# A change to a kernel

A Trainium2 kernel in raw Bass. Each change is traced through the code before it is run; then its result is given, and at the end why.

## The inputs

From the reference program:

~~~python
kernel_name = 'mk_adaln_ffn_d1_seqx_r2_3c370b'
_drawn_inputs = setup_inputs
def setup_inputs(seed: int=0):
    np.random.seed(seed)
    _w = jnp.asarray
    def _rec_inputs():
        import jax
        import jax.numpy as jnp
        _rk = jax.random.key(seed)
        x = -0.0003929 + 0.9999 * jax.random.normal(jax.random.fold_in(_rk, 1), (128, 128, 512), jnp.float32)
        _lenS = 128 - jax.random.randint(jax.random.fold_in(_rk, 7), (128,), 0, max(1, 128 // 4) + 1, jnp.int32)
        _lenS2 = 128 - jax.random.randint(jax.random.fold_in(_rk, 8), (128,), 0, max(1, 128 // 4) + 1, jnp.int32)
        itok_B_0_63 = jax.random.randint(jax.random.fold_in(_rk, 11), (128,), 0, 64, jnp.int32)
        return (x, itok_B_0_63)
    x, itok_B_0_63 = _rec_inputs()
    def _L0_cond_setup():
        import jax, jax.numpy as jnp
        import numpy as np
        NUM_CATEGORIES = 64
        INPUT_DIM = 512
        HIDDEN_DIM = 512
        B = 128
        S = 64
        key = jax.random.key(seed)
        kx, kc, kw = jax.random.split(key, 3)
        x = jax.random.normal(kx, (B, S, INPUT_DIM), dtype=jnp.float32)
        cat_ids = jax.random.randint(kc, (B,), 0, NUM_CATEGORIES, dtype=jnp.int32)
        W = 0.02 * jax.random.normal(kw, (NUM_CATEGORIES, INPUT_DIM, HIDDEN_DIM), dtype=jnp.float32)
        b = jnp.zeros((NUM_CATEGORIES, HIDDEN_DIM), dtype=jnp.float32)
        return {'x': x, 'cat_ids': cat_ids, 'W': W, 'b': b}
    _L0_cond_all = _L0_cond_setup()
    _L0_cond_in = {k: v for k, v in _L0_cond_all.items() if k in ('W', 'b')}
    del _L0_cond_all
    def _L0_ffn_setup():
        import jax, jax.numpy as jnp
        import numpy as np
        EPS = 1e-08
        key = jax.random.key(seed)
        kx, kw = jax.random.split(key)
        x = jax.random.normal(kx, (8, 2048, 512), dtype=jnp.float32)
        weight = jax.random.normal(kw, (512, 512), dtype=jnp.float32) * (1.0 / np.sqrt(512))
        return {'x': x, 'weight': weight}
    _L0_ffn_all = _L0_ffn_setup()
    _L0_ffn_in = {k: v for k, v in _L0_ffn_all.items() if k in ('weight',)}
    del _L0_ffn_all
    return {'x': x, 'itok_B_0_63': itok_B_0_63, 'L0_cond_W': _L0_cond_in['W'], 'L0_cond_b': _L0_cond_in['b'], 'L0_ffn_weight': _L0_ffn_in['weight']}
def setup_inputs(seed=0):
    import zlib
    import numpy as np
    out = dict(_drawn_inputs(seed))
    spreads = {'L0_cond_b': (0.0, 0.1)}
    factors = {}
    for name, (base, spread) in spreads.items():
        noise = np.random.default_rng([zlib.crc32(name.encode()), seed]).standard_normal(out[name].shape)
        drawn = base * np.exp(spread * noise) if base else spread * noise
        out[name] = jnp.asarray(drawn.astype(out[name].dtype))
    for name, factor in factors.items():
        out[name] = (out[name] * factor).astype(out[name].dtype)
    return out
~~~

## The kernel

This version passes the check below.

~~~python
import concourse.bass as bass
from concourse import mybir
from contextlib import ExitStack
F32 = mybir.dt.float32
F32R = mybir.dt.float32r
BF16 = mybir.dt.bfloat16
I32 = mybir.dt.int32
ALU = mybir.AluOpType
ACT = mybir.ActivationFunctionType
AX = mybir.AxisListType
P = 128
EPS = 1e-8
LEVELS = 127.0
ROUNDER = 1.5 * 2.0**23
NEW, W_OFFSET, BIAS_OFFSET, CATEGORY, COLUMNS = 0, 1, 2, 3, 4
def adaln_ffn(nc, x, itok, cond_w, cond_b, ffn_w, out):
    B, S, D = x.shape
    C, _, H = cond_w.shape
    O = ffn_w.shape[0]
    assert B == P and S == P and ffn_w.shape[1] == H and O == D
    KD, KH, KO = D // P, H // P, O // P
    U = 8
    W_RING, BIAS_RING, XT_RING, OUT_RING, Q_RING, PS_RING, STAT_RING = 4, 8, 4, 4, 2, 2, 4
    W_AHEAD, X_AHEAD, MM2_BEHIND = 3, 2, 2
    BUSY = (0, 11, 0)
    W_FREE = KD * H
    QUARTER = W_FREE // 4
    ACT_COLUMNS = W_FREE // 2
    POOL_COLUMNS = W_FREE // 2
    ctx = ExitStack()
    with ctx:
        def sb(name, shape, dt=F32):
            return ctx.enter_context(nc.sbuf_tensor("sb_" + name, shape, dt))
        def sem(name):
            return ctx.enter_context(nc.semaphore(name))
        w_raw = sb("w_raw", [P, W_RING * W_FREE])
        w_hi = sb("w_hi", [P, W_RING * W_FREE], F32R)
        w_lo = sb("w_lo", [P, W_RING * W_FREE], F32R)
        bias = sb("bias", [P, BIAS_RING * H])
        x_in = sb("x_in", [P, U, D])
        xT_hi = sb("xT_hi", [P, XT_RING, D], F32R)
        xT_lo = sb("xT_lo", [P, XT_RING, D], F32R)
        a_rounded = sb("a_rounded", [P, Q_RING, H])
        a_int = sb("a_int", [P, Q_RING, H], BF16)
        aT = sb("aT", [P, Q_RING, H], BF16)
        y_out = sb("y_out", [P, OUT_RING, O])
        absmax = sb("absmax", [P, STAT_RING])
        a_step = sb("a_step", [P, STAT_RING])
        a_inv = sb("a_inv", [P, STAT_RING])
        y_scale = sb("y_scale", [P, STAT_RING])
        ident = sb("ident", [P, P])
        ident_bf = sb("ident_bf", [P, P], BF16)
        ones = sb("ones", [P, P])
        rounder = sb("rounder", [P, 1])
        free_index = sb("free_index", [P, P])
        part_index = sb("part_index", [P, 1])
        cat_row_i = sb("cat_row_i", [P, B], I32)
        cat_col_i = sb("cat_col_i", [P, 1], I32)
        cat_row = sb("cat_row", [P, B])
        cat_col = sb("cat_col", [P, 1])
        key_row = sb("key_row", [P, B])
        key_col = sb("key_col", [P, 1])
        key_below = sb("key_below", [P, B])
        cat_below = sb("cat_below", [P, B])
        first_ids = sb("first_ids", [1, 3], I32)
        n_below = sb("n_below", [P, 1])
        rank = sb("rank", [P, 1])
        is_first = sb("is_first", [P, 1], BF16)
        later_cat = sb("later_cat", [P, B], BF16)
        place = sb("place", [P, B], BF16)
        cat_col_bf = sb("cat_col_bf", [P, 1], BF16)
        part_index_bf = sb("part_index_bf", [P, 1], BF16)
        n_cats_below = sb("n_cats_below", [P, 1], I32)
        slots = sb("slots", [P, 2], I32)
        w_offset_col = sb("w_offset_col", [P, 1], BF16)
        bias_offset_col = sb("bias_offset_col", [P, 1], BF16)
        table = sb("table", [1, B, COLUMNS], I32)
        element_table = sb("element_table", [1, B], I32)
        ffn_abs = sb("ffn_abs", [P, KO * H], BF16)
        ffn_raw = sb("ffn_raw", [P, KO, H])
        ffn_sum = sb("ffn_sum", [P, 1])
        w_scale = sb("w_scale", [P, 1])
        w_inv = sb("w_inv", [P, 1])
        ffn_plus = sb("ffn_plus", [P, KO, H], BF16)
        ffn_minus = sb("ffn_minus", [P, KO, H], BF16)
        ffn_tern = sb("ffn_tern", [P, KO, H], BF16)
        ffnT = sb("ffnT", [P, KH, O], BF16)
        marks = sb("marks", [P, 8])
        def ps(name, dt=F32):
            return ctx.enter_context(nc.psum_tensor("ps_" + name, [P, 512], dt))
        xT_ps = [ps(f"xT{n}") for n in range(PS_RING)]
        cond_ps = [ps(f"cond{n}") for n in range(PS_RING)]
        y_ps = [ps(f"y{n}") for n in range(PS_RING)]
        aT_ps = [ctx.enter_context(nc.psum_tensor(f"ps_aT{n}", [P, 1024], BF16)) for n in range(PS_RING)]
        cat_row_loaded = sem("cat_row_loaded")
        cat_col_loaded = sem("cat_col_loaded")
        ffn_loaded = sem("ffn_loaded")
        x_loaded = [sem(f"x_loaded{n}") for n in range(U)]
        w_loaded = [sem(f"w_loaded{n}") for n in range(U)]
        stored = [sem(f"stored{n}") for n in range(OUT_RING)]
        consts_done = sem("consts_done")
        start_dve = sem("start_dve")
        first_there = sem("first_there")
        placed = sem("placed")
        offsets_there = sem("offsets_there")
        ffn_summed = sem("ffn_summed")
        ffn_ternary = sem("ffn_ternary")
        table_done = sem("table_done")
        elements_done = sem("elements_done")
        counts_mm_done = sem("counts_mm_done")
        elements_mm_done = sem("elements_mm_done")
        table_mm_done = sem("table_mm_done")
        ffn_sum_mm_done = sem("ffn_sum_mm_done")
        ffn_T_done = sem("ffn_T_done")
        ffn_T_moved = sem("ffn_T_moved")
        ffn_T_moved_dve = sem("ffn_T_moved_dve")
        banks_opened = sem("banks_opened")
        start_hi_done = sem("start_hi_done")
        start_lo_done = sem("start_lo_done")
        pool_w_done = sem("pool_w_done")
        xT_done = sem("xT_done")
        x_hi_done = sem("x_hi_done")
        dve_hi_done = sem("dve_hi_done")
        x_lo_done = sem("x_lo_done")
        bias_seeded = sem("bias_seeded")
        cond_mm_done = sem("cond_mm_done")
        absmax_done = sem("absmax_done")
        a_step_done = sem("a_step_done")
        a_inv_done = sem("a_inv_done")
        y_scale_done = sem("y_scale_done")
        a_rounded_done = sem("a_rounded_done")
        a_taken = sem("a_taken")
        a_int_done = sem("a_int_done")
        aT_done = sem("aT_done")
        aT_moved = sem("aT_moved")
        y_mm_done = sem("y_mm_done")
        y_done = sem("y_done")
        cond_w_v = cond_w.rearrange("c (k p) h -> c p k h", p=P)
        block = ctx.enter_context(nc.Block())
        def row_of(eng, step, first, n):
            _, values = nc.values_load_multi_w_load_instructions(
                table[0:1, bass.ds(step, 1), first:first + n].rearrange("a s c -> a (s c)"),
                engines=[eng.engine], skip_runtime_bounds_check_because=
                "the table's entries are clamped or ranks among 128 when it is computed")
            return values
        def bounded(eng, value, most):
            return nc.s_assert_within(value, 0, most, skip_runtime_bounds_check_because=
                                      "the table's entries are clamped categories, ranks and slots")
        def element_of(eng, step):
            _, (element,) = nc.values_load_multi_w_load_instructions(
                element_table[0:1, bass.ds(step, 1)], engines=[eng.engine],
                skip_runtime_bounds_check_because="the elements of the table are ranks among 128")
            return bounded(eng, element, B - 1)
        def w_slot(eng, step):
            new, offset = row_of(eng, step, NEW, 2)
            return bounded(eng, new, 1), bounded(eng, offset, (W_RING - 1) * W_FREE)
        def over_steps(eng, body):
            for u in range(U):
                body(0, u, True, False)
            with eng.Fori(1, B // U - 1) as group:
                r0 = eng.snap(group * U)
                for u in range(U):
                    body(r0, u, False, False)
            for u in range(U):
                body(B - U, u, False, True)
        @block.sync
        def _(sp):
            sp.dma_start(cat_row_i[:, :], itok.rearrange("(a b) -> a b", a=1).to_broadcast([P, B])).then_inc(cat_row_loaded, 16)
            sp.dma_start(cat_col_i[:, :], itok.rearrange("(p a) -> p a", a=1)).then_inc(cat_col_loaded, 16)
            sp.dma_start(ffn_raw[:, :, :], ffn_w.rearrange("(k p) h -> p k h", p=P)).then_inc(ffn_loaded, 16)
            def store(step, u):
                element = element_of(sp, step)
                sp.dma_start(out[bass.ds(element, 1), :, :].rearrange("a s o -> (a s) o"),
                             y_out[:, u % OUT_RING, :]).then_inc(stored[u % OUT_RING], 16)
            def load_x(element, u):
                sp.dma_start(x_in[:, u, :],
                             x[bass.ds(element, 1), :, :].rearrange("a s d -> (a s) d")).then_inc(x_loaded[u], 16)
            def load_w(category, w_offset, bias_offset, u):
                sp.dma_start(
                    w_raw[:, bass.ds(w_offset, W_FREE)].rearrange("p (k h) -> p k h", k=KD),
                    cond_w_v[bass.ds(category, 1), :, :, :].rearrange("c p k h -> (c p) k h"),
                ).then_inc(w_loaded[u], 16)
                sp.dma_start(bias[:, bass.ds(bias_offset, H)],
                             cond_b[bass.ds(category, 1), :].to_broadcast([P, H])).then_inc(w_loaded[u], 16)
            sp.wait_ge(first_there, 1)
            _, (category, _, element) = nc.values_load_multi_w_load_instructions(
                first_ids[0:1, 0:3], engines=[sp.engine], skip_runtime_bounds_check_because=
                "a clamped category, and an element among 128")
            load_x(bounded(sp, element, B - 1), 0)
            load_w(bounded(sp, category, C - 1), 0, 0, 0)
            sp.wait_ge(elements_done, 1)
            for step in (1, 2):
                load_x(element_of(sp, step), step)
            sp.wait_ge(table_done, 1)
            def body(r0, u, first, last):
                r = r0 + u
                if not first:
                    sp.wait_ge(y_done, r - (U - 1))
                    store(r - U, u)
                if first and u == 0:
                    return
                new, w_offset, bias_offset, category = row_of(sp, r, NEW, 4)
                new = bounded(sp, new, 1)
                w_offset = bounded(sp, w_offset, (W_RING - 1) * W_FREE)
                bias_offset = bounded(sp, bias_offset, (BIAS_RING - 1) * H)
                category = bounded(sp, category, C - 1)
                with sp.If(new > 0):
                    if first and u >= W_RING:
                        if u - W_RING < W_AHEAD:
                            sp.wait_ge(start_lo_done, u - W_RING + KD - 1)
                            sp.wait_ge(pool_w_done, u - W_RING + 1)
                        else:
                            sp.wait_ge(absmax_done, u - W_RING - W_AHEAD + 2)
                    if not first or u - W_RING >= W_AHEAD:
                        sp.wait_ge(a_int_done, r - W_RING - W_AHEAD + 2)
                    load_w(category, w_offset, bias_offset, u)
                with sp.Else():
                    sp.sem_inc(w_loaded[u], 32)
                if not first or u >= 3:
                    load_x(element_of(sp, r), u)
            over_steps(sp, body)
            for u in range(U):
                sp.wait_ge(y_done, B - U + u + 1)
                store(B - U + u, u)
            for n in range(OUT_RING):
                sp.wait_ge(stored[n], 16 * (B // OUT_RING))
        @block.gpsimd
        def _(pool):
            pool.memset(ident[:, :], 1.0).then_inc(consts_done, 1)
            pool.memset(ones[:, :], 1.0).then_inc(consts_done, 1)
            pool.memset(rounder[:, :], ROUNDER).then_inc(consts_done, 1)
            pool.iota(free_index[:, :], [[1, P]], base=0, channel_multiplier=0,
                      allow_small_or_imprecise_dtypes=True).then_inc(consts_done, 1)
            pool.iota(part_index[:, :], [[1, 1]], base=0, channel_multiplier=1,
                      allow_small_or_imprecise_dtypes=True).then_inc(consts_done, 1)
            pool.wait_ge(consts_done, 5)
            pool.affine_select(out=ident[:, :], in_=ident[:, :], compare_op=ALU.is_equal, fill=0.0,
                               base=0, pattern=[[-1, P]], channel_multiplier=1).then_inc(consts_done, 1)
            def w_low(offset, n=POOL_COLUMNS):
                return pool.tensor_tensor(w_lo[:, bass.ds(offset, n)], w_raw[:, bass.ds(offset, n)],
                                          w_hi[:, bass.ds(offset, n)].bitcast(F32), ALU.subtract)
            pool.wait_ge(start_hi_done, KD)
            w_low((KD - 1) * H, H).then_inc(pool_w_done, 1)
            pool.wait_ge(table_done, 1)
            for step in (1, 2):
                new, offset = w_slot(pool, step)
                with pool.If(new > 0):
                    pool.wait_ge(start_hi_done, KD + step)
                    w_low(offset)
                pool.memset(marks[:, step:step + 1], 0.0).then_inc(pool_w_done, 1)
            def body(r0, u, first, last):
                r = r0 + u
                pool.wait_ge(a_rounded_done, r + 1)
                pool.sem_inc(a_taken, 1)
                pool.tensor_scalar(a_int[:, u % Q_RING, :], a_rounded[:, u % Q_RING, :],
                                   -ROUNDER, 1.0, ALU.add, ALU.mult).then_inc(a_int_done, 1)
                if not last or u + W_AHEAD < U:
                    new, offset = w_slot(pool, r + W_AHEAD)
                    with pool.If(new > 0):
                        pool.wait_ge(x_hi_done, r + X_AHEAD + 1)
                        w_low(offset)
            over_steps(pool, body)
        @block.scalar
        def _(act):
            def w_high(offset, n=W_FREE):
                return act.activation(w_hi[:, bass.ds(offset, n)], w_raw[:, bass.ds(offset, n)], ACT.Copy)
            def x_high(step, u):
                act.wait_ge(xT_done, step + 1)
                act.activation(xT_hi[:, u % XT_RING, :], xT_ps[u % PS_RING][:, :], ACT.Copy).then_inc(x_hi_done, 1)
            def bias_slot(step):
                (bias_offset,) = row_of(act, step, BIAS_OFFSET, 1)
                return bounded(act, bias_offset, (BIAS_RING - 1) * H)
            def seed(bias_offset, u):
                act.activation(cond_ps[u % PS_RING][:, :], bias[:, bass.ds(bias_offset, H)],
                               ACT.Copy).then_inc(bias_seeded, 1)
            act.wait_ge(consts_done, 3)
            act.activation(marks[:, 1:2], rounder[:, :], ACT.Abs)
            act.wait_ge(elements_mm_done, 1)
            act.activation(element_table[:, :], y_ps[1][0:1, 0:B], ACT.Copy).then_inc(elements_done, 1)
            act.wait_ge(ffn_loaded, 16)
            act.activation(ffn_abs[:, :], ffn_raw[:, :, :].rearrange("p k h -> p (k h)"), ACT.Abs,
                           accum_out=ffn_sum[:, 0:1]).then_inc(ffn_summed, 1)
            x_high(0, 0)
            act.wait_ge(w_loaded[0], 32)
            w_high(0, H).then_inc(start_hi_done, 1)
            act.wait_ge(banks_opened, PS_RING)
            seed(0, 0)
            for k in range(1, KD):
                w_high(k * H, H).then_inc(start_hi_done, 1)
            x_high(1, 1)
            act.wait_ge(table_done, 1)
            def start_high(step):
                new, offset = w_slot(act, step)
                with act.If(new > 0):
                    act.wait_ge(w_loaded[step], 32)
                    w_high(offset)
                act.activation(marks[:, 2 + step:3 + step], rounder[:, :], ACT.Copy).then_inc(start_hi_done, 1)
            start_high(1)
            bias_offset = bias_slot(1)
            act.wait_ge(w_loaded[1], 32)
            seed(bias_offset, 1)
            half = KH // PS_RING
            act.wait_ge(ffn_T_done, 1)
            act.activation(ffnT[:, 0:half, :].rearrange("p k o -> p (k o)"), aT_ps[0][:, 0:half * O],
                           ACT.Copy).then_inc(ffn_T_moved, 1)
            start_high(2)
            def body(r0, u, first, last):
                r = r0 + u
                if not last or u + PS_RING < U:
                    bias_offset = bias_slot(r + PS_RING)
                if not last or u + W_AHEAD < U:
                    new, offset = w_slot(act, r + W_AHEAD)
                    n = (u + W_AHEAD) % U
                    with act.If(new > 0):
                        act.wait_ge(w_loaded[n], (r + W_AHEAD - n) * (32 // U) + 32)
                        if not first or u:
                            act.wait_ge(cond_mm_done, r)
                        w_high(offset, ACT_COLUMNS)
                if not last or u + X_AHEAD < U:
                    if not first or u >= XT_RING - X_AHEAD:
                        act.wait_ge(cond_mm_done, r + X_AHEAD - XT_RING + 1)
                    x_high(r + X_AHEAD, (u + X_AHEAD) % U)
                def move(step, u):
                    act.wait_ge(aT_done, step + 1)
                    if not first or u >= Q_RING:
                        act.wait_ge(y_mm_done, step - Q_RING + 1)
                    act.activation(aT[:, u % Q_RING, :], aT_ps[u % PS_RING][:, 0:H], ACT.Copy).then_inc(aT_moved, 1)
                if not first or u:
                    move(r - 1, (u - 1) % U)
                if not first or u >= Q_RING:
                    act.wait_ge(a_int_done, r - Q_RING + 1)
                act.wait_ge(a_inv_done, r + 1)
                act.activation(a_rounded[:, u % Q_RING, :], cond_ps[u % PS_RING][:, :], ACT.Identity,
                               bias=rounder[:, 0:1], scale=a_inv[:, u % STAT_RING:u % STAT_RING + 1]).then_inc(a_rounded_done, 1)
                if last and u == U - 1:
                    move(r, u)
                if not last or u + PS_RING < U:
                    act.wait_ge(a_rounded_done, r + 1)
                    seed(bias_offset, (u + PS_RING) % U)
            over_steps(act, body)
        @block.vector
        def _(dve):
            begun = [0]
            def begin(instruction):
                begun[0] += 1
                instruction.then_inc(start_dve, 1)
            def done():
                dve.wait_ge(start_dve, begun[0])
            dve.wait_ge(cat_row_loaded, 16)
            begin(dve.tensor_scalar(cat_row[:, :], cat_row_i[:, :], 0.0, float(C - 1), ALU.max, ALU.min))
            dve.wait_ge(consts_done, 6)
            done()
            begin(dve.scalar_tensor_tensor(key_row[:, :], cat_row[:, :], float(B), free_index[:, :], ALU.mult, ALU.add))
            begin(dve.tensor_reduce(first_ids[0:1, 0:1], cat_row[0:1, :], AX.X, ALU.min))
            done()
            begin(dve.tensor_reduce(first_ids[0:1, 1:2], key_row[0:1, :], AX.X, ALU.min))
            done()
            dve.tensor_scalar(first_ids[0:1, 2:3], first_ids[0:1, 1:2], B - 1, None, ALU.bitwise_and).then_inc(first_there, 1)
            dve.wait_ge(cat_col_loaded, 16)
            begin(dve.tensor_scalar(cat_col[:, :], cat_col_i[:, :], 0.0, float(C - 1), ALU.max, ALU.min))
            done()
            begin(dve.scalar_tensor_tensor(key_col[:, :], cat_col[:, :], float(B), part_index[:, :], ALU.mult, ALU.add))
            begin(dve.tensor_scalar(cat_below[:, :], cat_row[:, :], cat_col[:, 0:1], None, ALU.is_lt))
            begin(dve.tensor_scalar(later_cat[:, :], cat_row[:, :], cat_col[:, 0:1], None, ALU.is_gt))
            done()
            begin(dve.tensor_copy(cat_col_bf[:, :], cat_col[:, :]))
            begin(dve.tensor_copy(part_index_bf[:, :], part_index[:, :]))
            begin(dve.tensor_scalar(key_below[:, :], key_row[:, :], key_col[:, 0:1], None, ALU.is_lt))
            begin(dve.tensor_reduce(n_below[:, :], cat_below[:, :], AX.X, ALU.add))
            done()
            begin(dve.tensor_reduce(rank[:, :], key_below[:, :], AX.X, ALU.add))
            done()
            begin(dve.tensor_tensor(is_first[:, :], rank[:, :], n_below[:, :], ALU.is_equal))
            dve.tensor_scalar(place[:, :], free_index[:, :], rank[:, 0:1], None, ALU.is_equal).then_inc(placed, 1)
            dve.wait_ge(counts_mm_done, 1)
            begin(dve.tensor_copy(n_cats_below[:, :], xT_ps[0][:, 0:1]))
            done()
            begin(dve.tensor_scalar(slots[:, 0:1], n_cats_below[:, :], W_RING - 1, None, ALU.bitwise_and))
            begin(dve.tensor_scalar(slots[:, 1:2], n_cats_below[:, :], BIAS_RING - 1, None, ALU.bitwise_and))
            done()
            begin(dve.tensor_scalar(w_offset_col[:, :], slots[:, 0:1], float(W_FREE), None, ALU.mult))
            dve.tensor_scalar(bias_offset_col[:, :], slots[:, 1:2], float(H), None, ALU.mult).then_inc(offsets_there, 1)
            begin(dve.tensor_copy(ident_bf[:, :], ident[:, :]))
            dve.wait_ge(table_mm_done, 1)
            dve.tensor_copy(table[:, :, :].rearrange("a b c -> a (b c)"), cond_ps[0][0:1, :]).then_inc(table_done, 1)
            dve.wait_ge(ffn_sum_mm_done, 1)
            begin(dve.tensor_scalar(w_scale[:, :], y_ps[0][:, 0:1], 1.0 / (O * H), EPS, ALU.mult, ALU.add))
            done()
            begin(dve.reciprocal(w_inv[:, :], w_scale[:, :]))
            done()
            begin(dve.tensor_scalar(ffn_plus[:, :, :], ffn_raw[:, :, :], w_inv[:, 0:1], 0.5, ALU.mult, ALU.is_gt))
            def w_low(offset, at=POOL_COLUMNS, n=W_FREE - POOL_COLUMNS):
                at = offset + at
                return dve.tensor_tensor(w_lo[:, bass.ds(at, n)], w_raw[:, bass.ds(at, n)],
                                         w_hi[:, bass.ds(at, n)].bitcast(F32), ALU.subtract)
            def x_low(step, u):
                dve.wait_ge(x_hi_done, step + 1)
                n = u % XT_RING
                dve.tensor_tensor(xT_lo[:, n, :], xT_ps[u % PS_RING][:, :], xT_hi[:, n, :].bitcast(F32),
                                  ALU.subtract).then_inc(x_lo_done, 1)
            x_low(0, 0)
            for k in range(KD - 1):
                dve.wait_ge(start_hi_done, k + 1)
                w_low(0, k * H, H).then_inc(start_lo_done, 1)
            begin(dve.tensor_scalar(ffn_minus[:, :, :], ffn_raw[:, :, :], w_inv[:, 0:1], -0.5, ALU.mult, ALU.is_lt))
            done()
            dve.tensor_tensor(ffn_tern[:, :, :], ffn_plus[:, :, :], ffn_minus[:, :, :], ALU.subtract).then_inc(ffn_ternary, 1)
            x_low(1, 1)
            for step in (1, 2):
                new, offset = w_slot(dve, step)
                with dve.If(new > 0):
                    dve.wait_ge(start_hi_done, KD + step)
                    w_low(offset)
                dve.memset(marks[:, 4 + step:5 + step], 0.0).then_inc(start_lo_done, 1)
            def result(step, u, first):
                dve.wait_ge(y_mm_done, step + 1)
                dve.wait_ge(y_scale_done, step + 1)
                if not first or u >= OUT_RING:
                    dve.wait_ge(stored[u % OUT_RING], (step - u % OUT_RING) * (16 // OUT_RING))
                dve.scalar_tensor_tensor(y_out[:, u % OUT_RING, :], y_ps[u % PS_RING][:, :],
                                         y_scale[:, u % STAT_RING:u % STAT_RING + 1], x_in[:, u, :],
                                         ALU.mult, ALU.add).then_inc(y_done, 1)
            def body(r0, u, first, last):
                r = r0 + u
                s = u % STAT_RING
                if not last or u + W_AHEAD < U:
                    new, w_offset = w_slot(dve, r + W_AHEAD)
                dve.wait_ge(cond_mm_done, r + 1)
                dve.tensor_reduce(absmax[:, s:s + 1], cond_ps[u % PS_RING][:, :], AX.X, ALU.max,
                                  apply_absolute_value=True).then_inc(absmax_done, 1)
                dve.wait_ge(absmax_done, r + 1)
                dve.tensor_scalar(a_step[:, s:s + 1], absmax[:, s:s + 1], EPS, 1.0 / LEVELS,
                                  ALU.add, ALU.mult).then_inc(a_step_done, 1)
                dve.wait_ge(a_step_done, r + 1)
                dve.reciprocal(a_inv[:, s:s + 1], a_step[:, s:s + 1]).then_inc(a_inv_done, 1)
                dve.tensor_tensor(y_scale[:, s:s + 1], a_step[:, s:s + 1], w_scale[:, :],
                                  ALU.mult).then_inc(y_scale_done, 1)
                if not last or u + X_AHEAD < U:
                    x_low(r + X_AHEAD, (u + X_AHEAD) % U)
                if not first or u >= MM2_BEHIND:
                    result(r - MM2_BEHIND, (u - MM2_BEHIND) % U, first)
                elif u == 0:
                    half = KH // PS_RING
                    dve.wait_ge(ffn_T_done, 2)
                    dve.tensor_copy(ffnT[:, half:KH, :].rearrange("p k o -> p (k o)"),
                                    aT_ps[1][:, 0:half * O]).then_inc(ffn_T_moved_dve, 1)
                if not last or u + W_AHEAD < U:
                    n = (u + W_AHEAD) % U
                    with dve.If(new > 0):
                        dve.wait_ge(w_loaded[n], (r + W_AHEAD - n) * (32 // U) + 32)
                        dve.tensor_copy(w_hi[:, bass.ds(w_offset + ACT_COLUMNS, W_FREE - ACT_COLUMNS)],
                                        w_raw[:, bass.ds(w_offset + ACT_COLUMNS, W_FREE - ACT_COLUMNS)]).then_inc(dve_hi_done, 1)
                        dve.wait_ge(dve_hi_done, r + 1)
                        dve.wait_ge(x_hi_done, r + X_AHEAD + 1)
                        w_low(w_offset)
                    with dve.Else():
                        dve.sem_inc(dve_hi_done, 1)
            over_steps(dve, body)
            for u in range(U - MM2_BEHIND, U):
                result(B - U + u, u, False)
        @block.tensor
        def _(pe):
            pe.wait_ge(placed, 1)
            pe.matmul(xT_ps[0][:, 0:1], later_cat[:, :], is_first[:, :], start=True, stop=True).then_inc(counts_mm_done, 1)
            pe.matmul(y_ps[1][0:1, 0:B], part_index_bf[:, 0:1], place[:, :], start=True, stop=True).then_inc(elements_mm_done, 1)
            table_ps = cond_ps[0][0:1, :].rearrange("a (b c) -> a b c", c=COLUMNS)
            pe.matmul(table_ps[:, :, NEW], is_first[:, 0:1], place[:, :], start=True, stop=False, skip_group_check=True)
            pe.matmul(table_ps[:, :, CATEGORY], cat_col_bf[:, 0:1], place[:, :], start=False, stop=False, skip_group_check=True)
            pe.wait_ge(offsets_there, 1)
            pe.matmul(table_ps[:, :, W_OFFSET], w_offset_col[:, 0:1], place[:, :], start=False, stop=False, skip_group_check=True)
            pe.matmul(table_ps[:, :, BIAS_OFFSET], bias_offset_col[:, 0:1], place[:, :], start=False, stop=True,
                      skip_group_check=True).then_inc(table_mm_done, 1)
            def x_transpose(step, u):
                pe.wait_ge(x_loaded[u], (step - u) * (16 // U) + 16)
                for k in range(KD):
                    last = pe.transpose(xT_ps[u % PS_RING][:, k * P:(k + 1) * P], x_in[:, u, k * P:(k + 1) * P], ident[:, :])
                last.then_inc(xT_done, 1)
            pe.wait_ge(table_done, 1)
            for n in range(PS_RING):
                for k in range(H // P):
                    opening = pe.matmul(cond_ps[n][:, k * P:(k + 1) * P], place[:, :], place[:, :],
                                        start=(k == 0), stop=(k == H // P - 1), skip_group_check=True)
                opening.then_inc(banks_opened, 1)
            pe.wait_ge(ffn_summed, 1)
            pe.matmul(y_ps[0][:, 0:1], ones[:, :], ffn_sum[:, :], start=True, stop=True).then_inc(ffn_sum_mm_done, 1)
            def keep_busy(n):
                for _ in range(n):
                    pe.matmul(y_ps[1][:, 0:B], place[:, :], place[:, :], start=True, stop=True)
            keep_busy(BUSY[0])
            x_transpose(0, 0)
            keep_busy(BUSY[1])
            x_transpose(1, 1)
            keep_busy(BUSY[2])
            def ffn_transpose():
                pe.wait_ge(ffn_ternary, 1)
                half = KH // PS_RING
                for k in range(KH):
                    for o in range(KO):
                        at = (k % half) * O + o * P
                        last = pe.transpose(aT_ps[k // half][:, at:at + P],
                                            ffn_tern[:, o, k * P:(k + 1) * P], ident_bf[:, :])
                    if k % half == half - 1:
                        last.then_inc(ffn_T_done, 1)
            def body(r0, u, first, last):
                r = r0 + u
                def second_product(step, u):
                    pe.wait_ge(aT_moved, step + 1)
                    if not first or u >= PS_RING:
                        pe.wait_ge(y_done, step - PS_RING + 1)
                    for k in range(KH):
                        last_mm = pe.matmul(y_ps[u % PS_RING][:, :], aT[:, u % Q_RING, k * P:(k + 1) * P],
                                            ffnT[:, k, :], start=(k == 0), stop=(k == KH - 1))
                    last_mm.then_inc(y_mm_done, 1)
                def a_transpose(step, u):
                    if first and step == 0:
                        pe.wait_ge(ffn_T_moved, 1)
                    elif first and step == 1:
                        pe.wait_ge(ffn_T_moved_dve, 1)
                    pe.wait_ge(a_int_done, step + 1)
                    if not first or u >= PS_RING:
                        pe.wait_ge(aT_moved, step - PS_RING + 1)
                    for k in range(KH):
                        last_t = pe.transpose(aT_ps[u % PS_RING][:, k * P:(k + 1) * P],
                                              a_int[:, u % Q_RING, k * P:(k + 1) * P], ident_bf[:, :])
                    last_t.then_inc(aT_done, 1)
                _, offset = w_slot(pe, r)
                def x_ahead():
                    pe.wait_ge(x_lo_done, r + X_AHEAD - PS_RING + 1)
                    x_transpose(r + X_AHEAD, (u + X_AHEAD) % U)
                start = first and u == 0
                if not start and (not last or u + X_AHEAD < U):
                    x_ahead()
                pe.wait_ge(x_lo_done, r + 1)
                if first and 0 < u < W_AHEAD:
                    pe.wait_ge(start_lo_done, KD - 1 + u)
                    pe.wait_ge(pool_w_done, u + 1)
                pe.wait_ge(bias_seeded, r + 1)
                n = u % XT_RING
                for k in range(KD):
                    if start and k < KD - 1:
                        pe.wait_ge(start_lo_done, k + 1)
                    elif start:
                        pe.wait_ge(pool_w_done, 1)
                    x_hi_k = xT_hi[:, n, k * P:(k + 1) * P]
                    x_lo_k = xT_lo[:, n, k * P:(k + 1) * P]
                    w_hi_k = w_hi[:, bass.ds(offset + k * H, H)]
                    w_lo_k = w_lo[:, bass.ds(offset + k * H, H)]
                    ps_cond = cond_ps[u % PS_RING][:, :]
                    pe.matmul(ps_cond, x_hi_k, w_hi_k, start=False, stop=False, skip_group_check=True)
                    pe.matmul(ps_cond, x_hi_k, w_lo_k, start=False, stop=False, skip_group_check=True)
                    last_mm = pe.matmul(ps_cond, x_lo_k, w_hi_k, start=False, stop=(k == KD - 1), skip_group_check=True)
                last_mm.then_inc(cond_mm_done, 1)
                if start:
                    x_ahead()
                    ffn_transpose()
                if not first or u >= 1:
                    a_transpose(r - 1, (u - 1) % U)
                if not first or u >= MM2_BEHIND:
                    second_product(r - MM2_BEHIND, (u - MM2_BEHIND) % U)
                if last and u == U - 1:
                    second_product(r - 1, u - 1)
                    a_transpose(r, u)
                    second_product(r, u)
            over_steps(pe, body)
def kernel(x, itok_B_0_63, L0_cond_W, L0_cond_b, L0_ffn_weight):
    import numpy as np
    import concourse.bacc as bacc
    from concourse.bass_utils import run_bass_kernel_spmd
    nc = bacc.Bacc("TRN2", target_bir_lowering=False, num_devices=1)
    arrays, args = {}, []
    given = {"x": x, "itok": itok_B_0_63, "cond_w": L0_cond_W, "cond_b": L0_cond_b, "ffn_w": L0_ffn_weight}
    for name, a in given.items():
        a = np.ascontiguousarray(a)
        arrays[name] = a
        args.append(nc.dram_tensor(name, a.shape, mybir.dt.from_np(a.dtype), kind="ExternalInput").ap())
    out = nc.dram_tensor("out", x.shape, mybir.dt.float32, kind="ExternalOutput").ap()
    adaln_ffn(nc, *args, out)
    return run_bass_kernel_spmd(nc, [arrays], core_ids=[0]).results[0]["out"]
~~~

## The check

Each version is built for the chip and then run in the instruction-level simulator with its race detector on. The run must end, and the outputs must be finite and agree with the reference within bounds. A version can fail by a data race, a semaphore race, a deadlock, NaN or inf, wrong values, a read of memory that it has not written, or a refusal by the build. The simulator fills memory that was never written with NaN and refuses most reads of bytes that still belong to an earlier tile. The race detector takes semaphore waits and drains, with what follows from them, as order. Queue order serves between TensorE's matmuls and transposes, except in the row-tile case below; on another engine it does not order a compute instruction's write after an earlier compute instruction's read, whatever the distance. It also counts as data races, when nothing orders them, two engines on one PSUM bank and 32-partition quadrant, reads included; two matmuls from different row tiles of one tiling mode into one bank and quadrant; and two Pool instructions in which different Q7 cores both read or both write the same 16 partitions, the cores being counted from each operand's start partition. A wait on an engine's compute instruction covers its earlier compute instructions. Most reads of SBUF or PSUM bytes last written under another tensor's name are refused, padding included.

## Change 1, to the kernel above

~~~diff
--- before.py
+++ after.py
@@ -26,7 +26,7 @@
     W_FREE = KD * H
     QUARTER = W_FREE // 4
     ACT_COLUMNS = W_FREE // 2
-    POOL_COLUMNS = W_FREE // 2
+    POOL_COLUMNS = W_FREE * 5 // 8
     ctx = ExitStack()
     with ctx:
         def sb(name, shape, dt=F32):
~~~

### Trace

1. The diff has one hunk: `POOL_COLUMNS` goes from `W_FREE // 2` to `W_FREE * 5 // 8`. With KD = 4 and H = 512, `W_FREE` is 2048, so the value goes from 1024 to 1280. It sets the default `n` of Pool's `w_low`, and the default `at` and `n` of the Vector `w_low`. The buffers are `w_raw`, `w_hi` and `w_lo`. `ACT_COLUMNS` stays 1024. No semaphore, bank or tensor size changes.

2. Do the two halves of `w_lo` still tile a slot? Pool writes columns 0..1279 of the slot. Vector writes from `offset + 1280` with n = 2048 - 1280 = 768, so 1280..2047. There is no gap and no overlap. The largest offset is 3 * 2048 = 6144, and 6144 + 2048 = 8192 is the tensor's width. Operands remain fp32-sized SBUF tensors starting at partition 0, so the bounds and forms close.

3. Step 0 passes explicit sizes: Vector does `w_low(0, k * H, H)` for k = 0..2, and Pool does `w_low((KD - 1) * H, H)`. Neither uses the constant. That part is unaltered.

4. In steps 1 and 2, who writes `w_hi` columns 1024..1279 before Pool reads them? `start_high` calls `w_high(offset)` with its default `n=W_FREE`, so ScalarE writes all 2048 columns and then increments `start_hi_done` by a later activation. Pool has `pool.wait_ge(start_hi_done, KD + step)`, that is 5 and 6. The check counts that wait as covering ScalarE's earlier instructions. It closes for the opening.

5. From the step whose r + 3 is 3 on, the writers split. ScalarE does `w_high(offset, ACT_COLUMNS)`, columns 0..1023. Vector does `dve.tensor_copy(w_hi[:, bass.ds(w_offset + ACT_COLUMNS, W_FREE - ACT_COLUMNS)], ...)`, columns 1024..2047, and increments `dve_hi_done`. Pool's `w_low(offset)` now reads `w_hi` 0..1279, so 256 columns, 1024..1279, come from Vector. Which wait on Pool covers that copy?

6. Pool's body waits on `a_rounded_done >= r + 1` and, inside the If, on `x_hi_done >= r + X_AHEAD + 1`. Take r = 0: these are 1 and 3. `x_hi_done` reaches 3 with ScalarE's `x_high(2, 2)`, issued after its half of `w_high`, so columns 0..1023 are covered. The only wait on `dve_hi_done` is Vector's own.

7. Could the order follow indirectly? `a_rounded_done` 1 follows `a_inv_done` 1, which Vector issues before its copy. `x_hi_done` 3 follows `xT_done` 3, whose transpose follows PE's `x_lo_done` wait of r + 1 = 1, an early value. At r = 0 nothing in that chain follows Vector's copy for step 3. A middle trip, r = 40, is alike: Pool needs `a_rounded_done` 41 and `x_hi_done` 43; PE's transpose for step 42 needs `x_lo_done` 41, from Vector's body 38. Vector's copy for step 43 sits at the end of its body 40, after `x_low(42)` and `result(38)`. ScalarE's matching work needs nothing later than `a_inv_done` 41. So the read and the write are unordered.

8. Is the branch taken? `new` is `is_first` placed by rank. With 128 draws from 64 categories many ranks at or above 3 open a new category, so both guarded blocks run many times. For r = 125..127 the last group omits them, but the middle groups suffice.

9. Do other uses of the moved columns hold? SP's reload of `w_raw` for step r waits `a_int_done >= r - 5`, which follows Pool's body r - 7; an old occupant of the slot began no later than r - 4, so its `w_low` was in body r - 7 or before. For `w_lo`, Pool writes after `x_hi_done`, behind ScalarE's `cond_mm_done >= r` in the same branch; the slot's old category ended by step r - 1. PE reads step r after `a_transpose(r - 2)` in its previous body waited on `a_int_done` r - 1, and that instruction follows Pool's `w_low` of body r - 3. These close.

10. The finding is a read of `w_hi` 1024..1279 by Pool against Vector's write, with no semaphore between them. The Trainium skill's architecture page says engines run in parallel and synchronize only through semaphores. Stale or unwritten bytes, hence wrong values or NaN, are possible on an unlucky schedule, but the missing order exists on every schedule. The forecast is a data race in SBUF.

Verdict before the run: it fails with a data race (chance of passing: 3 in 100).

### Result

The version failed with a data race.

~~~text
RaceCondition: Single-core race (core 0)
READ(sb_w_hi) without proper synchronization with prior op WRITE(sb_w_hi) which is DVE instruction #53, but this READ is only synchronized with DVE instructions through #49.
Prior Instruction I-3200 : DVE TensorCopy out=[dt.float32r@sb_w_hi_set:R[DVE_tmp_3207][[8192, 128], [1, 1024]]] in=[dt.float32@sb_w_raw_set:R[DVE_tmp_3205][[8192, 128], [1, 1024]]]  update:S[dve_hi_done]++1
Current Instruction I-1496 :  PL TensorTensor out=[dt.float32r@sb_w_lo_set:R[Pool_tmp_1503][[8192, 128], [1, 1280]]] in=[dt.float32@sb_w_raw_set:R[Pool_tmp_1499][[8192, 128], [1, 1280]], dt.float32@sb_w_hi_set:R[Pool_tmp_1501][[8192, 128], [1, 1280]]] op=AluOpType.subtract 
~~~

## Trying a fix

Steps 5 to 7 found this: the `sb_w_hi` write is DVE #53, the 1024-column TensorCopy that increments `dve_hi_done`; Pool's 1280-column TensorTensor read is ordered only through #49. Pool needs `dve_hi_done` at r + 1 before `w_low`; the opening steps need nothing.

~~~diff
--- before.py
+++ after.py
@@ -259,4 +259,5 @@
                     with pool.If(new > 0):
                         pool.wait_ge(x_hi_done, r + X_AHEAD + 1)
+                        pool.wait_ge(dve_hi_done, r + 1)
                         w_low(offset)
             over_steps(pool, body)
~~~

Vector adds one to `dve_hi_done` per body in either branch, so r + 1 covers the copy for step r + 3. Later increments follow the counted ones on Vector. That copy needs at most `a_int_done` r, which Pool's body r - 1 supplies before its own `w_low`, so no cycle appears. Slot reuse stays ordered through `cond_mm_done` r + 1 and PE's earlier `a_int_done` wait. The remaining risk is how the detector treats the branched increments. Chance of passing: 90 in 100.

The patched version passed the check.

The run confirms that `pool.wait_ge(dve_hi_done, r + 1)` cures the fault with `POOL_COLUMNS` kept at 1280; the patched version was not run on a chip. The race detector and the value check both passed, so the worry about branched increments did not come true. Given up is an overlap: where a category is new, Pool's `w_low` starts only after Vector's `x_low`, `result` and copy of the same body.

## Why change 1 failed

The deciding rule is that of the Trainium skill's architecture page: engines run in parallel and synchronize only through semaphores. Before the change `POOL_COLUMNS` equalled `ACT_COLUMNS`, so in the body Pool read only ScalarE's half of `w_hi`, which its `x_hi_done` wait covers. A chip would be exposed too, since Pool may subtract bytes that the copy has not yet written; that is not run.

The trace in hindsight. The forecast was right. Step 5 found the 256 columns that come from Vector, and steps 6 and 7 decided the case by showing that Pool's waits reach no further than `a_inv_done`, ahead of Vector's copy. The message confirms the pair of engines, the tensor and the widths. The patched version passed with one added wait on Pool, which agrees with steps 4 and 9: neither the opening nor the reuse of slots needed a repair. The wrong values or NaN named in step 10 were not shown by any run.

To carry over. When a constant moves the border of work split between engines, compare it with the border at which the operand's writers split, and check that the reader is ordered, by its own wait or through a chain of other waits, after every write that now fills part of its range.
